# A change to a kernel

A Trainium2 kernel in raw Bass. Each change is traced through the code before it is run; then its result is given, and at the end why.

## The inputs

From the reference program:

~~~python
kernel_name = 'mk_flamingo_gated_d2_seqx_r8_be4e16'
~~~

The reference program's inputs, by name, type and shape:

~~~text
x: float32 [4, 512, 128]
ctx_1024: float32 [4, 77, 128]
mask_SxS2_ik0: int32 [512, 77]
g_xattn: float32 [2]
g_ffn: float32 [2]
L0_xattn_Wq: float32 [128, 128]
L0_xattn_Wkv: float32 [128, 256]
L0_xattn_Wo: float32 [128, 128]
L0_xattn_bo: float32 [128]
L0_ffn_Wr: float32 [128, 8]
L0_ffn_br: float32 [8]
L0_ffn_W1: float32 [8, 128, 256]
L0_ffn_b1: float32 [8, 256]
L0_ffn_W2: float32 [8, 256, 128]
L0_ffn_b2: float32 [8, 128]
L1_xattn_Wq: float32 [128, 128]
L1_xattn_bq: float32 [128]
L1_xattn_Wk: float32 [128, 128]
L1_xattn_bk: float32 [128]
L1_xattn_Wv: float32 [128, 128]
L1_xattn_bv: float32 [128]
L1_xattn_Wo: float32 [128, 128]
L1_xattn_bo: float32 [128]
L1_ffn_w_gate: float32 [8, 128]
L1_ffn_w_gate_proj: float32 [8, 256, 128]
L1_ffn_w_up_proj: float32 [8, 256, 128]
L1_ffn_w_down_proj: float32 [8, 128, 256]
~~~

## The kernel

This version passes the check below. Parts that the changes do not touch are left out, as marked.

~~~python
from contextlib import ExitStack
import concourse.bass as bass
from concourse import mybir
F32 = mybir.dt.float32
F32R = mybir.dt.float32r
BF16 = mybir.dt.bfloat16
I32 = mybir.dt.int32
ALU = mybir.AluOpType
ACT = mybir.ActivationFunctionType
AX = mybir.AxisListType
P = 128
D = 128
LAYERS = 2
NB, SEQ, KEYS = 4, 512, 77
TPB = SEQ // P
NT = NB * TPB
TOKENS = NB * SEQ
# ... lines 18 to 20 left out
KT = 3
KROWS = 103
KSIZE = [min(KROWS, GK - KROWS * j) for j in range(KT)]
NS = KT * GROUPS
SCALE = float(HD) ** -0.5
EPS = 1e-5
E, HID = 8, 256
HC = HID // P
# ... lines 29 to 35 stand in the diff
PARTS = 4
PART_NB = 2
PART_TOKENS = PART_NB * SEQ
TILES = [(PART_TOKENS * CHOICES[p // 2] + E * (P - 1)) // P for p in range(PARTS)]
FIRST = [sum(TILES[:p]) for p in range(PARTS)]
REGION = PART_TOKENS + P
BLOCKS = REGION // P
# ... lines 43 to 48 stand in the diff
C_HM = C_SIN + SEQ
C_HMV = C_HM + HPG
C_U = C_HMV + KT * 32
C_DESC = C_U + P
C_EB = C_DESC + E
C_K128 = C_EB + E
C_LT = C_K128 + EXPERT_BLOCKS
C_J = C_LT + E * E
C_END = C_J + max(TILES)
# ... lines 58 to 64 left out
SCORE_BANKS, RING = 2, 3
AUG_KEY = 32
AT = {
    "results": -30, "stats": -26, "normalise": -25, "bias": 9, "turn": -22, "project": -20, "high": -19, "low": -19,
    "split": -3, "augment": -2, "weigh0": 5, "weigh1": 9, "weigh2": 13, "sums": 13, "den": 15, "widen": 15, "rden": 17,
    "output": 18, "stats2": 19, "normalise2": 23, "turn2": 23, "router": 25, "route_exp": 26, "ranks": 28,
    "plan": 30, "scatter0": 29, "scatter1": 31, "scatter2": 34, "scatter3": 35,
}
MAX_FIRST = -12
MAX_UNITS = [1, 2, 2, 2, 1, 2, 2, 2, 1, 1]
FRONT = {"results", "stats", "normalise", "turn", "project", "high", "low"}
SECOND_FRONT = 6
# ... lines 77 to 83 stand in the diff
KEYS_AT = [-21, LAST + 12]
KEYS_SPREAD_AT = [-18, LAST + 34]
VALUES_AT = [[-2, -1, 0], [LAST + 35, LAST + 37, LAST + 39]]
BLOCKS_AT = [-17, LAST + 37]
SET_UP_AT = -14
MASK_AT = -5
def at_step(n, stage):
    l, b = divmod(n, NB)
    return SECOND * l + (SECOND_FRONT if b == 1 and stage in FRONT else NS * b) + AT[stage]
def due(stage, k):
    return [n for n in range(LAYERS * NB) if at_step(n, stage) == k]
# ... lines 95 to 103 left out
def part_of(n):
    return n // PART_NB
# ... lines 106 to 109 left out
def layer_of(j):
    return int(j >= FIRST[2])
def bcast(ap, axis, n):
    ap = ap.unsqueeze(axis)
    shape = list(ap.shape)
    shape[axis] = n
    return ap.broadcast_to(shape)
def two_layers(nc, x_in, ctx_in, ctxk_in, mask_in, gates_in, w0_in, w1_in, f0_in, f1_in, const_in, aug_in, ids_in, pad_in, out):
    w_in, f_in = [w0_in, w1_in], [f0_in, f1_in]
    with ExitStack() as ctx:
        def sb(name, shape, dt=F32):
            return ctx.enter_context(nc.sbuf_tensor(name, shape, dt))
        def pb(name):
# ... lines 123 to 130 stand in the diff
        cos, sin = cst[:, C_COS:C_COS + SEQ], cst[:, C_SIN:C_SIN + SEQ]
        hm = cst[:, C_HM:C_HM + HPG]
        hmv = cst[:, C_HMV:C_HMV + KT * 32].rearrange("p (j c) -> p j c", j=KT)
        desc, ebase = cst[:, C_DESC:C_DESC + E], cst[:, C_EB:C_EB + E]
        probs = sb("probs", [P, NS, SEQ])
        fw = sb("fw", [P, SLOTS, max(FW)])
# ... lines 137 to 181 left out
        pay = [sb(f"pay{c}", [P, 2 * TPB, PAY]) for c in range(2)]
# ... lines 183 to 199 left out
        slot = [sb(f"slot{c}", [P, NT], I32) for c in range(2)]
# ... lines 201 to 205 left out
        let = sb("let", [P, max(TILES), E])
        ej = sb("ej", [P, max(TILES)])
        kj = sb("kj", [P, max(TILES)])
        bj = sb("bj", [P, max(TILES)])
        meta = [sb(f"meta{p}", [1, 2, TILES[p]], I32) for p in range(PARTS)]
        pad_row = sb("pad_row", [1, E])
        pad_at = [sb(f"pad_at{p}", [1, E], I32) for p in range(PARTS)]
        xt = sb("xt", [P, ROWS, PAY])
        xT = [sb(f"xT{i}", [P, P]) for i in range(2)]
# ... lines 215 to 222 stand in the diff
        ps_t = pb("ps_t")
        ps_n = pb("ps_n")
        ps_d = pb("ps_d")
        up_bank = ps_s
        turn_bank = [ps_n, ps_d]
        vtmp = [yin[0], [probs[:, NS // 2 + j, :] for j in range(KT)]]
        kr2, cxk = yin[0][2][:, 0:NB * KEYS], yin[0][3][:, 0:NB * KEYS]
        ld_x = [sem(f"ld_x{b}") for b in range(NB)]
        ld_m = sem("ld_m")
        ld_i, ld_g = sem("ld_i"), sem("ld_g")
        ld_id, ld_c, ld_k, ld_kv, ld_aug = sem("ld_id"), sem("ld_c"), sem("ld_k"), sem("ld_kv"), sem("ld_aug")
        ld_w = [sem(f"ld_w{l}") for l in range(LAYERS)]
        ld_qk = sem("ld_qk")
        ld_pad = sem("ld_pad")
        s_select = sem("s_select")
        padded = [sem(f"padded{p}") for p in range(PARTS)]
        s_aug, s_tanh, s_const, s_masked = sem("s_aug"), sem("s_tanh"), sem("s_const"), sem("s_masked")
        s_tgbo = sem("s_tgbo")
        ring_full, ring_used = sem("ring_full"), sem("ring_used")
        k_split, k_full, k_even, k_odd, ks_ok = sem("k_split"), sem("k_full"), sem("k_even"), sem("k_odd"), sem("ks_ok")
        pad_ok = sem("pad_ok")
        run_ok = sem("run_ok")
        s_vb = sem("s_vb")
        var1, rstd1_ok, nrm_ok, nrmT_ok, nT_ok = sem("var1"), sem("rstd1_ok"), sem("nrm_ok"), sem("nrmT_ok"), sem("nT_ok")
        rot_ok, q_ok, qh_ok, ql_ok, qspread = sem("rot_ok"), sem("q_ok"), sem("qh_ok"), sem("ql_ok"), [[sem(f"qspread{i}_{g}") for g in range(GROUPS)] for i in range(3)]
        augt_ok, augt_tr, augT_ok = sem("augt_ok"), sem("augt_tr"), sem("augT_ok")
        mask_tr, maskT_ok = sem("mask_tr"), sem("maskT_ok")
        sc_full, exp_ok, pv_ok, nd_ok = sem("sc_full"), sem("exp_ok"), sem("pv_ok"), sem("nd_ok")
        rdx_ok = sem("rdx_ok")
        den_tr, rd_ok, rd_tr, att_ok = sem("den_tr"), sem("rd_ok"), sem("rd_tr"), sem("att_ok")
        xb_ok = sem("xb_ok")
        var2, rstd2_ok, nrm2_ok, pay_tr, nT2_ok = sem("var2"), sem("rstd2_ok"), sem("nrm2_ok"), sem("pay_tr"), sem("nT2_ok")
        pay2_ok = sem("pay2_ok")
        sh_ok, ex_ok, ohs_ok, slot_ok, scattered = sem("sh_ok"), sem("ex_ok"), sem("ohs_ok"), sem("slot_ok"), [sem(f"scattered{n}") for n in range(LAYERS * NB)]
        meta_ok = sem("meta_ok")
# ... lines 258 to 265 stand in the diff
        def pay_rows(n):
            return slice((n % 2) * TPB, (n % 2 + 1) * TPB)
        def score_tile(s):
            return s // GROUPS, s % GROUPS
        class Count:
            def __init__(self, n=0):
                self.n = n
            def next(self):
                self.n += 1
# ... lines 275 to 282 stand in the diff
            return xt[:, j % ROWS, :]
        def return_at(b):
            return RETURN_AT + 3 * b if b < PART_NB else END + b
        @block.sync
        def _(sp):
            sp.dma_start(x[:, 0:TPB, :], x_in[:, 0:TPB, :]).then_inc(ld_x[0], 16)
            sp.dma_start(cst[:, 0:C_FRONT], const_in[:, 0:C_FRONT]).then_inc(ld_id, 16)
            sp.dma_start(cxk[:, :], ctxk_in).then_inc(ld_k, 16)
            sp.dma_start(w[0][:, 0:W_V], w_in[0][:, 0:W_V]).then_inc(ld_qk, 16)
            sp.dma_start(cst[:, C_FRONT:C_END], const_in[:, C_FRONT:C_END]).then_inc(ld_c, 16)
            sp.dma_start(x[:, TPB:2 * TPB, :], x_in[:, TPB:2 * TPB, :]).then_inc(ld_x[1], 16)
            sp.dma_start(w[0][:, W_V:W_END], w_in[0][:, W_V:W_END]).then_inc(ld_w[0], 16)
            sp.dma_start(augf, aug_in).then_inc(ld_aug, 16)
            sp.dma_start(cx4[:, :, :, :], ctx_in).then_inc(ld_kv, 16)
            sp.dma_start(maski[:, :, :], mask_in).then_inc(ld_m, 16)
            for b in range(2, NB):
                sp.dma_start(x[:, b * TPB:(b + 1) * TPB, :], x_in[:, b * TPB:(b + 1) * TPB, :]).then_inc(ld_x[b], 16)
            sp.dma_start(ids[:, :, :], ids_in).then_inc(ld_i, 16)
            sp.dma_start(pad[:, :], pad_in).then_inc(ld_pad, 16)
            def spread_q(n):
                if n >= 3:
                    sp.wait_ge(sc_full, NS * (n - 2))
                for g in range(GROUPS):
                    for half, ready in enumerate((qh_ok, ql_ok)):
                        if g == 0:
                            sp.wait_ge(ready, n + 1)
                        for c in range(2):
                            rows = 64 * c + 32 * half
# ... lines 311 to 320 stand in the diff
                for e in range(E):
                    at = offsets[e]
                    sp.dma_start(routed[p].rearrange("k c -> (k c)")[bass.ds(at, P * PAY)].rearrange("(p c) -> p c", p=P), pad[:, :]).then_inc(padded[p], 16)
            weights_at, rows_from = [{}, {}, {}, {}], [{}, {}, {}, {}]
            def offsets(p, row, t, count, last):
                _, values = nc.values_load_multi_w_load_instructions(
                    meta[p][0:1, row, t:t + count], engines=(mybir.EngineType.SP,), min_val=0, max_val=last,
                    skip_runtime_bounds_check_because="plan clamps it")
                return {t + i: v for i, v in enumerate(values)}
            def load_weights(p, t):
                l, j = p // 2, FIRST[p] + t
                if t == 0:
                    sp.wait_ge(meta_ok, p + 1)
                if t % SLOTS == 0:
                    weights_at[p].update(offsets(p, 0, t, min(SLOTS, TILES[p] - t), (E - 1) * P * FW[l]))
                if j >= SLOTS:
                    sp.wait_ge(f_y, j - SLOTS + 1)
                sp.dma_start(weights_of(j)[:, 0:FW[l]], f_in[l].rearrange("e p f -> (e p f)")[bass.ds(weights_at[p][t], P * FW[l])].rearrange("(p f) -> p f", p=P)).then_inc(w_ld[j % SLOTS], 16)
            def load_rows(p, t):
                j = FIRST[p] + t
# ... lines 341 to 381 stand in the diff
                    for t in range(TILES[p]):
                        if k == TILE_AT[p] + max(-1, t - ROWS_AHEAD):
                            load_rows(p, t)
                for n in due("low", k):
                    spread_q(n)
                    if n == 1:
                        sp.dma_start(w[1][:, :], w_in[1]).then_inc(ld_w[1], 16)
                        dummy_rows()
            sp.wait_ge(o_put, 16 * NB)
        @block.gpsimd
        def _(pool):
            chain = Count()
            def link(ins):
                ins.then_inc(s_pool, 1)
                pool.wait_ge(s_pool, chain.next() + 1)
# ... lines 397 to 408 left out
            def add_q(n):
# ... lines 410 to 412 left out
                nc.gpsimd.tensor_tensor(qr1[:, :], qr1[:, :], qr2[:, :], ALU.add).then_inc(q_ok, 1)
            def add_bias(n):
                l, b = divmod(n, NB)
                pool.wait_ge(s_tgbo, l + 1)
                pool.wait_ge(nrm_ok, n + 1)
                xb = x[:, b * TPB:(b + 1) * TPB, :]
                nc.gpsimd.tensor_tensor(xb, xb, bcast(tgbo[l][:, :], 1, TPB), ALU.add).then_inc(xb_ok, 1)
            def scatter(n, i):
                l, b = divmod(n, NB)
                if i == 0:
                    pool.wait_ge(slot_ok, n + 1)
                    if l:
                        pool.wait_ge(pay2_ok, n - NB + 1)
                for c in range(CHOICES[l]):
# ... lines 427 to 448 stand in the diff
                        add_q(n)
                for n in due("stats", k):
                    power(var1, ve, rstd, rstd1_ok, n)
                for n in due("bias", k):
                    add_bias(n)
                for n in due("stats2", k):
                    power(var2, ve2, rstd2, rstd2_ok, n)
                for n in due("normalise2", k):
                    if n >= NB:
                        second_copy(n)
# ... lines 459 to 466 stand in the diff
            act.dma_start(gates[:, :], gates_in).then_inc(ld_g, 16)
            act.wait_ge(ld_g, 16)
            nc.scalar.activation(tg[:, :], gates[:, :], ACT.Tanh).then_inc(s_tanh, 1)
            act.wait_ge(s_select, 1)
            act.wait_ge(ld_id, 16)
            for c in range(2):
                nc.scalar.activation(select[:, c, :, 2 * c:2 * c + 2, :], bcast(ident.rearrange("p (g r) -> p g r", g=GROUPS), 2, 2), ACT.Copy).then_inc(s_select, 1)
            def copy_nT(n):
                act.wait_ge(nrmT_ok, n + 1)
                nc.scalar.activation(nT[:, :], ps_t[:, :], ACT.Copy).then_inc(nT_ok, 1)
            def high_q(n):
# ... lines 478 to 481 left out
                nc.scalar.activation(qhl[0][n % 2][:, :], qr1[:, :], ACT.Copy).then_inc(qh_ok, 1)
            def copy_augT(n):
# ... lines 484 to 486 left out
                nc.scalar.activation(augT[n % 2][:, :], ps_t[:, :], ACT.Copy).then_inc(augT_ok, 1)
            def exps(n, s):
                j, g = score_tile(s)
                act.wait_ge(sc_full, NS * n + s + 1)
                if n and g == 0:
                    act.wait_ge(pv_ok, KT * (n - 1) + j + 1)
                nc.scalar.activation(probs[0:KSIZE[j], s, :], ps_s[(NS * n + s) % SCORE_BANKS][0:KSIZE[j], :], ACT.Exp, scale=SCALE).then_inc(exp_ok, 1)
            def copy_nd(n):
                act.wait_ge(pv_ok, KT * (n + 1))
                if n:
                    act.wait_ge(att_ok, n)
                nc.scalar.activation(dens[:, :], ps_d[:, :], ACT.Copy).then_inc(nd_ok, 1)
                nc.scalar.activation(nums[:, :], ps_n[:, :], ACT.Copy).then_inc(nd_ok, 1)
            def widen_rd(n):
# ... lines 501 to 503 left out
                nc.scalar.activation(rdx[:, :].rearrange("p (q d) -> p q d", d=HD),
                                     bcast(rd[:, :, :].rearrange("p t h -> p (t h)"), 2, HD), ACT.Copy).then_inc(rdx_ok, 1)
            def copy_nT2(n):
                act.wait_ge(pay_tr, n + 1)
                nc.scalar.activation(nT2[:, :], ps_t[:, :], ACT.Copy).then_inc(nT2_ok, 1)
# ... lines 509 to 514 left out
            def take_keys():
                for g in range(0, GROUPS, 2):
                    act.wait_ge(k_full, g + 1)
                    nc.scalar.activation(ksp[:, g * NB * KEYS:(g + 1) * NB * KEYS], ps_s[0][:, 0:NB * KEYS], ACT.Copy).then_inc(k_even, 1)
# ... lines 519 to 527 left out
            def relu(j):
                act.wait_ge(f_up, j + 1)
                for c in range(HC):
                    last = nc.scalar.activation(hid[j % 2][:, c, :], up_bank[j % 2][:, c * P:(c + 1) * P], ACT.Relu,
                                                bias=weights_of(j)[:, FW[0] - HC + c:FW[0] - HC + c + 1])
                last.then_inc(f_hid, 1)
            def tanh(j):
                act.wait_ge(f_up, j + 1)
                nc.scalar.activation(tanhs[j % 2], up_bank[j % 2][:, 0:HID], ACT.Tanh, scale=0.5).then_inc(f_th, 1)
            def read_turned(p, t):
                j, d = FIRST[p] + t, FIRST[p] + t - LAG_DOWN
                bank = turn_bank[t % 2]
                act.wait_ge(f_bank, turn_step(p, t) + 1)
# ... lines 541 to 549 stand in the diff
                if k == MASK_AT:
                    act.wait_ge(mask_tr, 1)
                    nc.scalar.activation(maskT[:, :], ps_t[:, :], ACT.Copy).then_inc(maskT_ok, 1)
                for n in due("turn", k):
                    copy_nT(n)
                for n in due("high", k):
                    high_q(n)
                    if n == 0:
                        act.wait_ge(ld_aug, 16)
                        nc.scalar.activation(aug[:, :, :].rearrange("p g k -> p (g k)"), augf, ACT.Copy).then_inc(s_aug, 1)
                for n in due("augment", k):
# ... lines 561 to 580 left out
        def _(pe):
# ... lines 582 to 588 left out
            def keys(l):
                pe.wait_ge(ld_w[l] if l else ld_qk, 16)
                pe.wait_ge(ld_k, 16)
                for c in ((W_K,) if l else (W_K, W_KR)):
                    nc.tensor.matmul(ring()[:, 0:NB * KEYS], w[l][:, c:c + D], cxk[:, :], start=True, stop=True).then_inc(ring_full, 1)
            def spread_keys(l):
# ... lines 595 to 597 left out
                for g in range(GROUPS):
                    if l == 0 and g >= 2:
                        pe.wait_ge((k_even, k_odd)[g % 2], 1)
                    bank = (ring() if l else ps_s[g % 2])[:, 0:NB * KEYS]
# ... lines 602 to 604 left out
            def values(l, j):
# ... lines 606 to 609 left out
                bank = ring()
                for b in range(NB):
                    src = cx4[:, b, :, :].rearrange("p h k -> p (h k)")[:, KROWS * j:KROWS * j + KSIZE[j]]
# ... lines 613 to 621 left out
            def project(n):
                pe.wait_ge(nT_ok, n + 1)
                for c in ((W_Q, W_QR) if n < NB else (W_Q,)):
                    nc.tensor.matmul(ring()[:, :], w[n // NB][:, c:c + D], nT[:, :], start=True, stop=True).then_inc(ring_full, 1)
# ... lines 626 to 628 left out
            def scores_for_max(n, u):
# ... lines 630 to 635 left out
                bank = ring()
# ... lines 637 to 640 left out
                nc.tensor.matmul(bank[:, 0:GK], qs[n % 3][:, g, i * P:(i + 1) * P], ks[:, g, b, :], start=not l, stop=True).then_inc(ring_full, 1)
# ... lines 642 to 644 left out
            def scores(n, s):
# ... lines 646 to 654 left out
                bank = ps_s[k % SCORE_BANKS][0:KSIZE[j], :]
                lo, hi = KROWS * j, KROWS * j + KSIZE[j]
                nc.tensor.matmul(bank, ks[:, g, b, lo:hi], qs[n % 3][:, g, :], start=True, stop=False)
                nc.tensor.matmul(bank, aug[:, g, lo:hi], augT[n % 2][:, :], start=False, stop=True).then_inc(sc_full, 1)
            def weigh(n, j):
                l, b = divmod(n, NB)
                pe.wait_ge(exp_ok, NS * n + GROUPS * (j + 1))
                if j == 0:
                    if b == 0:
                        pe.wait_ge(s_vb, KT * (l + 1))
# ... lines 665 to 671 stand in the diff
                        last = nc.tensor.matmul(bank[32 * g:32 * g + 32, :], lhs(g), probs[0:kk, j * GROUPS + g, :],
                                                start=j == 0, stop=j == KT - 1)
                last.then_inc(pv_ok, 1)
            def den_to_tokens(n):
                pe.wait_ge(nd_ok, 2 * n + 1)
# ... lines 677 to 680 left out
            def output(n):
                pe.wait_ge(att_ok, n + 1)
                bank = ring()
# ... lines 684 to 689 left out
            def router(n):
                pe.wait_ge(nT2_ok, n + 1)
                bank = ring()
# ... lines 693 to 695 left out
            def ranks(n):
# ... lines 697 to 700 left out
                bank = ring()
# ... lines 702 to 706 left out
                nc.tensor.matmul(bank[:, 0:TPB * E], ones16[:, :], bcast(run[part_of(n)][:, n % PART_NB, :], 1, TPB), start=False, stop=True).then_inc(ring_full, 1)
            def totals(p):
                pe.wait_ge(run_ok, PART_NB * (p + 1))
                nc.tensor.matmul(ring()[:, 0:E], ones16[:, :], run[p][:, PART_NB, :], start=True, stop=True).then_inc(ring_full, 1)
            def turn_and_down(p, t):
                l, j, d = p // 2, FIRST[p] + t, FIRST[p] + t - LAG_DOWN
                bank = turn_bank[t % 2]
                if t == 0 and p % 2 == 0:
                    pe.wait_ge(exp_ok, NS * NB * (l + 1))
# ... lines 716 to 722 stand in the diff
                    pe.wait_ge(r_ld[j % ROWS], 16 * (j // ROWS + 1))
                    last = nc.tensor.transpose(bank[:, 0:P], rows_of(j)[:, 0:D], ident)
                if t >= LAG_DOWN:
                    pe.wait_ge(f_hid, d + 1)
                    dn0 = 2 * HID if l else HID
                    for c in range(HC):
                        last = nc.tensor.matmul(bank[:, P:P + D], hid[d % 2][:, c, :], weights_of(d)[:, dn0 + c * D:dn0 + (c + 1) * D], start=c == 0, stop=c == HC - 1)
                last.then_inc(f_bank, 1)
            def up(p, j):
                pe.wait_ge(f_xT, j + 1)
                pe.wait_ge(w_ld[j % SLOTS], 16 * (j // SLOTS + 1))
                for c in range(2 * HC if p >= 2 else HC):
                    last = nc.tensor.matmul(up_bank[j % 2][:, c * P:(c + 1) * P], weights_of(j)[:, c * P:(c + 1) * P], xT[j % 2][:, :], start=True, stop=True)
# ... lines 736 to 782 left out
        def _(dve):
            unit, chain = Count(), Count()
            def link(ins):
                ins.then_inc(s_dve, 1)
                dve.wait_ge(s_dve, chain.next() + 1)
# ... lines 788 to 791 left out
            def keys(l):
# ... lines 793 to 795 left out
                if l == 0:
                    nc.vector.tensor_tensor(kr1[:, :].rearrange(shape, b=NB), a.rearrange(shape, b=NB), bcast(cos[:, 0:KEYS], 1, NB),
                                            ALU.mult).then_inc(ring_used, 1)
                    a = ring()[:, 0:NB * KEYS]
                    nc.vector.tensor_tensor(kr2[:, :].rearrange(shape, b=NB), a.rearrange(shape, b=NB), bcast(sin[:, 0:KEYS], 1, NB),
                                            ALU.mult).then_inc(ring_used, 1)
                    dve.wait_ge(ring_used, unit.n)
                    link(nc.vector.tensor_tensor(kr1[:, :], kr1[:, :], kr2[:, :], ALU.add))
                else:
                    nc.vector.tensor_scalar(kr1[:, :], a, wl[:, W_BK:W_BK + 1], None, ALU.add).then_inc(ring_used, 1)
# ... lines 806 to 811 left out
            def values(l, j):
                kk = KSIZE[j]
                if j == 0:
                    dve.wait_ge(ld_w[l], 16)
                    nc.vector.tensor_scalar(tgbo[l][:, :], w[l][:, W_BO:W_BO + D], tg[:, 2 * l:2 * l + 1], None, ALU.mult).then_inc(s_tgbo, 1)
                a = ring()
                if l:
                    dve.wait_ge(pv_ok, KT * NB * l)
# ... lines 820 to 823 left out
                nc.vector.tensor_tensor(dst, vtmp[l][j][0:kk, :].rearrange("p (q c) -> p q c", c=32), bcast(hmv[0:kk, j, :], 1, NB * GROUPS), ALU.mult).then_inc(s_vb, 1)
            def take_keys(l):
                if l:
                    dve.wait_ge(pv_ok, KT * NB * l)
                for g in range(GROUPS) if l else range(1, GROUPS, 2):
                    if l:
                        bank = ring()
                    else:
                        bank = ps_s[1]
                        dve.wait_ge(k_full, g + 1)
                    nc.vector.tensor_copy(ksp[:, g * NB * KEYS:(g + 1) * NB * KEYS], bank[:, 0:NB * KEYS]).then_inc(k_odd, 1)
# ... lines 835 to 846 left out
            def set_up():
# ... lines 848 to 851 left out
                nc.vector.tensor_scalar(augt[1][:, :, AUG_KEY:AUG_KEY + KEYS], maski[:, :, :], 0.0, MASKED, ALU.is_equal, ALU.mult).then_inc(s_masked, 1)
# ... lines 853 to 878 left out
            def rotate(n):
# ... lines 880 to 883 left out
                if n < NB:
                    nc.vector.tensor_tensor(qr1[:, :], a[:, :], cos, ALU.mult).then_inc(ring_used, 1)
                    a = ring()
                    nc.vector.tensor_tensor(qr2[:, :], a[:, :], sin, ALU.mult).then_inc(ring_used, 1)
                    dve.wait_ge(ring_used, unit.n)
                    dve.sem_inc(rot_ok, 1)
                else:
                    nc.vector.tensor_scalar(qr1[:, :], a[:, :], wl[:, W_BQ:W_BQ + 1], None, ALU.add).then_inc(ring_used, 1)
# ... lines 892 to 921 left out
            def weigh_out(n):
                dve.wait_ge(rd_tr, n + 1)
                dve.wait_ge(nd_ok, 2 * n + 2)
                nc.vector.tensor_tensor(att[:, :], ps_t[:, :], nums[:, :], ALU.mult).then_inc(att_ok, 1)
            def residual(n):
# ... lines 927 to 929 left out
                nc.vector.scalar_tensor_tensor(xs(n).rearrange("p t c -> p (t c)"), a[:, :], tg[:, 2 * l:2 * l + 1],
                                               xs(n).rearrange("p t c -> p (t c)"), ALU.mult, ALU.add).then_inc(ring_used, 1)
                dve.wait_ge(ring_used, unit.n)
            def normalise2(n):
                dve.wait_ge(rstd2_ok, n + 1)
                dve.wait_ge(var2, n + 1)
                if n >= 2:
                    dve.wait_ge(scattered[n - 2], 16 * TPB * CHOICES[(n - 2) // NB])
# ... lines 938 to 944 left out
            def choose(n):
# ... lines 946 to 951 left out
                if l == 0:
                    nc.vector.tensor_tensor(shifted[:, :, :], lg[:, :, :], bcast(mx[0][:, :], 2, E), ALU.subtract).then_inc(sh_ok, 1)
                    link(nc.vector.tensor_copy(ohs[:, :, :], oh[0][:, :, :]))
                    src = oh[0]
                else:
                    link(nc.vector.scalar_tensor_tensor(lg2[:, :, :], oh[0][:, :, :], MASKED, lg[:, :, :], ALU.mult, ALU.add))
                    best(lg2, mx[1], oh[1])
                    nc.vector.tensor_tensor(shifted[:, :, 0], mx[1][:, :], mx[0][:, :], ALU.subtract).then_inc(sh_ok, 1)
                    link(nc.vector.tensor_tensor(ohs[:, :, :], oh[0][:, :, :], oh[1][:, :, :], ALU.add))
                    src = ohs
                dve.sem_inc(ohs_ok, 1)
                link(nc.vector.tensor_reduce(tally[:, :], src[:, :, :].rearrange("p t e -> p e t"), AX.X, ALU.add))
                now = run[part_of(n)]
# ... lines 965 to 971 stand in the diff
            def gate_and_slots(n):
# ... lines 973 to 979 stand in the diff
                if l == 0:
                    nc.vector.tensor_reduce(se[:, :], expd[:, :, :], AX.X, ALU.add)
                else:
                    nc.vector.tensor_scalar(re[:, :], se[:, :], 1.0, None, ALU.add)
                link(nc.vector.tensor_tensor(rk[:, :, :], a[:, 0:TPB * E].rearrange("p (t e) -> p t e", t=TPB), bcast(ebase, 1, TPB), ALU.add))
                dve.sem_inc(ring_used, 1)
                nc.vector.reciprocal(ginv[:, :], (re if l else se)[:, :])
                for c in range(CHOICES[l]):
                    last = nc.vector.tensor_tensor(picked[c][:, :, :], rk[:, :, :], oh[c][:, :, :], ALU.mult)
                link(last)
                nc.vector.tensor_scalar(gcol[0], ginv[:, :], scale, 0.5 if l else 1.0, ALU.mult, ALU.mult)
                for c in range(CHOICES[l]):
                    last = nc.vector.tensor_reduce(row[c][:, :], picked[c][:, :, :], AX.X, ALU.add)
                link(last)
                if l:
                    nc.vector.tensor_tensor(gcol[1], gcol[0], se[:, :], ALU.mult)
                for c in range(CHOICES[l]):
                    last = nc.vector.tensor_copy(slot[c][:, now], row[c][:, :])
                last.then_inc(slot_ok, 1)
# ... lines 999 to 1006 stand in the diff
                link(nc.vector.tensor_tensor(cumx[:, :, :], bcast(tiles[:, :], 1, E), cst[:, C_LT:C_LT + E * E].rearrange("p (e f) -> p e f", e=E), ALU.mult))
                link(nc.vector.tensor_reduce(cum[:, :], cumx[:, :, :], AX.X, ALU.add))
                jj = cst[:, C_J:C_J + nt]
                link(nc.vector.tensor_tensor(le[:, 0:nt, :], bcast(cum[:, :], 1, nt), bcast(jj, 2, E), ALU.is_le))
                nc.vector.tensor_tensor(let[:, 0:nt, :], le[:, 0:nt, :], bcast(tiles[:, :], 1, nt), ALU.mult)
                link(nc.vector.tensor_reduce(ej[:, 0:nt], le[:, 0:nt, :], AX.X, ALU.add))
                link(nc.vector.tensor_reduce(kj[:, 0:nt], let[:, 0:nt, :], AX.X, ALU.add))
# ... lines 1014 to 1020 stand in the diff
                nc.vector.scalar_tensor_tensor(silu[j % 2], tanhs[j % 2], 1.0, bank[:, 0:HID], ALU.add, ALU.mult).then_inc(f_silu, 1)
                dve.wait_ge(f_silu, j - FIRST[2] + 1)
                nc.vector.tensor_tensor(hid[j % 2][:, :, :].rearrange("p c t -> p (c t)"), silu[j % 2], bank[:, HID:2 * HID], ALU.mult).then_inc(f_hid, 1)
            def read_turned(p, t):
                j, d = FIRST[p] + t, FIRST[p] + t - LAG_DOWN
                bank = turn_bank[t % 2]
                dve.wait_ge(f_bank, turn_step(p, t) + 1)
# ... lines 1028 to 1039 stand in the diff
                    last = nc.vector.tensor_tensor(dst, dst, yin[c][b], ALU.add)
                    if c < CHOICES[l] - 1:
                        link(last)
                last.then_inc(x_ok, 1)
            for k in STEPS:
                for n, u in max_units(k):
                    maxima(n, u)
                for n in due("den", k):
# ... lines 1048 to 1082 left out
                for n in due("results", k):
                    if n >= NB:
                        add_results(0, n - NB)
                        dve.wait_ge(x_ok, n - NB + 1)
                for n in due("stats", k):
                    front_stats(n)
                for n in due("normalise", k):
# ... lines 1090 to 1096 stand in the diff
                    if p >= 2 and LAG_UP <= t < TILES[p] + LAG_UP:
                        hidden(FIRST[p] + t - LAG_UP)
                for b in range(NB):
                    if k == return_at(b) + 2:
                        add_results(1, b)
def _constants():
    import numpy as np
    c = np.zeros((P, C_END), np.float32)
# ... lines 1105 to 1175 left out
~~~

## The check

Each version is built for the chip and then run in the instruction-level simulator with its race detector on. The run must end, and the outputs must be finite and agree with the reference within bounds. A version can fail by a data race, a semaphore race, a deadlock, NaN or inf, wrong values, a read of memory that it has not written, or a refusal by the build. The simulator fills memory that was never written with NaN and refuses most reads of bytes that still belong to an earlier tile.

## Change 1, to the kernel above

~~~diff
--- before.py
+++ after.py
@@ -29,7 +29,7 @@
 MASKED = -1e30
 CLAMP = 1e25
 SLOTS = 8
-ROWS = 10
+ROWS = 14
 SHORT = 4
 LAG_UP, LAG_DOWN, LAG_OUT = 1, 3, 4
 CHOICES = [1, 2]
@@ -43,6 +43,7 @@
 EXPERT_BLOCKS = PART_TOKENS // P
 DUMMY = E * BLOCKS
 PAY = D + 2
+ROW = [D, PAY]
 FW = [2 * HID + D + HC, 3 * HID]
 NOROW = 1 << 20
 C_ID, C_COS, C_SIN = 0, P, P + SEQ
@@ -77,7 +78,7 @@
 LAST = NS * (NB - 1)
 SECOND = 102
 TILE_AT = [51, 74, SECOND + 51, SECOND + 76]
-WEIGHTS_AHEAD, ROWS_AHEAD = 5, 4
+WEIGHTS_AHEAD, ROWS_AHEAD = 5, 7
 RETURN_AT = TILE_AT[2] + TILES[2] + LAG_OUT + 4
 END = TILE_AT[3] + TILES[3] + LAG_OUT
 STEPS = range(AT["results"], END + 2 * NB + 1)
@@ -123,8 +124,8 @@
             return ctx.enter_context(nc.psum_tensor(name, [P, 512], F32))
         def sem(name):
             return ctx.enter_context(nc.semaphore(name))
-        routed = [nc.dram_tensor(f"routed{p}", (DUMMY * P + P, PAY), F32, kind="Internal").ap() for p in range(PARTS)]
-        expert_out = [nc.dram_tensor(f"expert_out{l}", (CHOICES[l] * TOKENS, D), F32, kind="Internal").ap() for l in range(LAYERS)]
+        routed = [nc.dram_tensor(f"routed{p}", ((DUMMY + (1 if p // 2 else TILES[p])) * P, ROW[p // 2]), F32, kind="Internal").ap() for p in range(PARTS)]
+        expert_out = nc.dram_tensor("expert_out", (CHOICES[1] * TOKENS, D), F32, kind="Internal").ap()
         x = sb("x", [P, NT, D])
         cst = sb("cst", [P, C_END])
         ident = cst[:, C_ID:C_ID + P]
@@ -215,8 +216,7 @@
         hid = [sb(f"hid{i}", [P, HC, P]) for i in range(2)]
         tanhs = [qr1[:, i * HID:(i + 1) * HID] for i in range(2)]
         silu = [qr2[:, i * HID:(i + 1) * HID] for i in range(2)]
-        yb = [sb(f"yb{i}", [P, D]) for i in range(2)]
-        yo = [sb(f"yo{i}", [P, D]) for i in range(SHORT)]
+        gates0 = sb("gates0", [P, NT])
         yin = [[sb(f"yin{b}", [P, SEQ])[:, :] for b in range(NB)], [probs[:, b, :] for b in range(NB)]]
         ps_s = [pb(f"ps_s{i}") for i in range(SCORE_BANKS)]
         ps_a = [pb(f"ps_a{i}") for i in range(RING)]
@@ -258,8 +258,8 @@
         s_dve, s_act, s_pool = sem("s_dve"), sem("s_act"), sem("s_pool")
         w_ld, r_ld = [sem(f"w_ld{i}") for i in range(SLOTS)], [sem(f"r_ld{i}") for i in range(ROWS)]
         f_bank, f_xT, f_up, f_hid = sem("f_bank"), sem("f_xT"), sem("f_up"), sem("f_hid")
-        f_th, f_silu, f_yb, f_y = sem("f_th"), sem("f_silu"), sem("f_yb"), sem("f_y")
-        f_put = [sem(f"f_put{i}") for i in range(SHORT)]
+        f_th, f_silu, f_y = sem("f_th"), sem("f_silu"), sem("f_y")
+        f_put = [sem(f"f_put{i}") for i in range(ROWS)]
         y_ld = [[[sem(f"y_ld{l}_{b}_{c}") for c in range(CHOICES[l])] for b in range(NB)] for l in range(LAYERS)]
         x_ok, o_put = sem("x_ok"), sem("o_put")
         block = ctx.enter_context(nc.Block())
@@ -275,8 +275,8 @@
                 return self.n - 1
         def turn_step(p, t):
             return sum(TILES[q] + LAG_DOWN for q in range(p)) + t
-        def puts_through(j, i):
-            return 16 * len([m for m in range(j) if m % SHORT == i])
+        def puts_of(i, j):
+            return 16 * len(range(i, j, ROWS))
         def weights_of(j):
             return fw[:, j % SLOTS, :]
         def rows_of(j):
@@ -311,10 +311,10 @@
                             sp.dma_start(qs[n % 3][rows:rows + 32, g, :].bitcast(F32), qhl[half][n % 2][32 * g:32 * g + 32, :].bitcast(F32)).then_inc(qspread[n % 3][g], 16)
             def dummy_rows():
                 sp.wait_ge(ld_pad, 16)
-                for p in range(PARTS):
+                for p in range(PART_NB, PARTS):
                     sp.dma_start(routed[p][DUMMY * P:(DUMMY + 1) * P, :], pad[:, :]).then_inc(padded[p], 16)
             def pad_rows(p):
-                sp.wait_ge(pad_ok, p + 1)
+                sp.wait_ge(pad_ok, p - PARTS // 2 + 1)
                 _, offsets = nc.values_load_multi_w_load_instructions(
                     pad_at[p][0:1, :], engines=(mybir.EngineType.SP,), min_val=0, max_val=(DUMMY - 1) * P * PAY,
                     skip_runtime_bounds_check_because="no expert has more rows than a part has tokens")
@@ -341,41 +341,47 @@
                 if t == 0:
                     for n in range(PART_NB * p, PART_NB * (p + 1)):
                         sp.wait_ge(scattered[n], 16 * TPB * CHOICES[p // 2])
-                    sp.wait_ge(padded[p], 16 * (E + 1))
+                    if p // 2:
+                        sp.wait_ge(padded[p], 16 * (E + 1))
                 if t % SLOTS == 0:
-                    rows_from[p].update(offsets(p, 1, t, min(SLOTS, TILES[p] - t), DUMMY * P * PAY))
+                    rows_from[p].update(offsets(p, 1, t, min(SLOTS, TILES[p] - t), (DUMMY + (0 if p // 2 else TILES[p] - 1)) * P * ROW[p // 2]))
                 if j >= ROWS:
-                    sp.wait_ge(f_put[(j - ROWS) % SHORT], puts_through(j - ROWS + 1, (j - ROWS) % SHORT))
-                sp.dma_start(rows_of(j), routed[p].rearrange("k c -> (k c)")[bass.ds(rows_from[p][t], P * PAY)].rearrange("(p c) -> p c", p=P)).then_inc(r_ld[j % ROWS], 16)
-            def load_results(n):
-                l, b = divmod(n, NB)
-                p = part_of(n)
-                if n % PART_NB == 0:
-                    for i in range(SHORT):
-                        sp.wait_ge(f_put[i], puts_through(FIRST[p] + TILES[p], i))
-                    if l:
-                        sp.wait_ge(pv_ok, KT * NB * LAYERS)
-                for c in range(CHOICES[l]):
-                    src = expert_out[l][c * TOKENS + b * SEQ:c * TOKENS + (b + 1) * SEQ, :].rearrange("(t p) d -> p t d", p=P)
-                    if l and not c:
+                    sp.wait_ge(f_put[j % ROWS], puts_of(j % ROWS, j))
+                sp.dma_start(rows_of(j)[:, 0:ROW[p // 2]], tile_rows(p, t)).then_inc(r_ld[j % ROWS], 16)
+            def tile_rows(p, t):
+                size = P * ROW[p // 2]
+                return routed[p].rearrange("k c -> (k c)")[bass.ds(rows_from[p][t], size)].rearrange("(p c) -> p c", p=P)
+            def keep_tile(p, t):
+                j = FIRST[p] + t
+                sp.wait_ge(f_y, j + 1)
+                sp.dma_start(tile_rows(p, t), rows_of(j)[:, 0:D]).then_inc(f_put[j % ROWS], 16)
+            def load_results(b):
+                p = part_of(NB + b)
+                if b % PART_NB == 0:
+                    for i in range(ROWS):
+                        sp.wait_ge(f_put[i], puts_of(i, FIRST[p] + TILES[p]))
+                    sp.wait_ge(pv_ok, KT * NB * LAYERS)
+                for c in range(CHOICES[1]):
+                    src = expert_out[c * TOKENS + b * SEQ:c * TOKENS + (b + 1) * SEQ, :].rearrange("(t p) d -> p t d", p=P)
+                    if not c:
                         sp.wait_ge(x_ok, b + 1)
-                    sp.dma_start(yin[c][b].rearrange("p (t c) -> p t c", c=D), src).then_inc(y_ld[l][b][c], 16)
+                    sp.dma_start(yin[c][b].rearrange("p (t c) -> p t c", c=D), src).then_inc(y_ld[1][b][c], 16)
             def store(b):
                 sp.wait_ge(x_ok, NB + b + 1)
                 sp.dma_start(out[:, b * TPB:(b + 1) * TPB, :], x[:, b * TPB:(b + 1) * TPB, :]).then_inc(o_put, 16)
             for k in STEPS:
                 for p in plans(k):
-                    pad_rows(p)
-                for n in due("results", k):
-                    if n >= NB:
-                        load_results(n - NB)
+                    if p // 2:
+                        pad_rows(p)
                 for b in range(NB):
                     if k == return_at(b):
-                        load_results(NB + b)
+                        load_results(b)
                     if k == return_at(b) + 2:
                         store(b)
                 for p in range(PARTS):
                     planned = at_step(PART_NB * p + PART_NB - 1, "plan")
+                    if p < 2 and LAG_OUT <= k - TILE_AT[p] < TILES[p] + LAG_OUT:
+                        keep_tile(p, k - TILE_AT[p] - LAG_OUT)
                     for t in range(TILES[p]):
                         if k == max(planned, TILE_AT[p] + t - WEIGHTS_AHEAD):
                             load_weights(p, t)
@@ -427,22 +433,33 @@
                     t = b * TPB + i
                     pool.indirect_dma_start(
                         out=routed[part_of(n)], out_offset=bass.IndirectOffsetOnAxis(ap=slot[c][:, t:t + 1], axis=0),
-                        in_=pay[c][:, (b % 2) * TPB + i, :], in_offset=None).then_inc(scattered[n], 16)
+                        in_=pay[c][:, (b % 2) * TPB + i, 0:ROW[l]], in_offset=None).then_inc(scattered[n], 16)
             def second_copy(n):
                 at = pay_rows(n)
                 pool.wait_ge(nrm2_ok, n + 1)
                 if n >= NB + 2:
                     pool.wait_ge(scattered[n - 2], 16 * TPB * CHOICES[1])
                 nc.gpsimd.tensor_copy(pay[1][:, at, 0:D], pay[0][:, at, 0:D]).then_inc(pay2_ok, 1)
-            last_row = [pool.alloc_register(f"last_row{l}") for l in range(LAYERS)]
-            for l in range(LAYERS):
-                pool.reg_mov(last_row[l], CHOICES[l] * TOKENS - 1)
+            last_row = pool.alloc_register("last_row")
+            pool.reg_mov(last_row, CHOICES[1] * TOKENS - 1)
             def put_tile(p, t):
-                l, j = p // 2, FIRST[p] + t
+                j = FIRST[p] + t
                 pool.wait_ge(f_y, j + 1)
                 pool.indirect_dma_start(
-                    out=expert_out[l], out_offset=bass.IndirectOffsetOnAxis(ap=rows_of(j)[:, D:D + 1].bitcast(I32), axis=0),
-                    in_=yo[j % SHORT][:, :], in_offset=None, bounds_check=last_row[l], oob_is_err=False).then_inc(f_put[j % SHORT], 16)
+                    out=expert_out, out_offset=bass.IndirectOffsetOnAxis(ap=rows_of(j)[:, D:D + 1].bitcast(I32), axis=0),
+                    in_=rows_of(j)[:, 0:D], in_offset=None, bounds_check=last_row, oob_is_err=False).then_inc(f_put[j % ROWS], 16)
+            def gather(b):
+                p = part_of(b)
+                if b % PART_NB == 0:
+                    for i in range(ROWS):
+                        pool.wait_ge(f_put[i], puts_of(i, FIRST[p] + TILES[p]))
+                if b == 0:
+                    pool.wait_ge(s_vb, KT)
+                for i in range(TPB):
+                    t = b * TPB + i
+                    pool.indirect_dma_start(
+                        out=yin[0][b][:, i * D:(i + 1) * D], out_offset=None,
+                        in_=routed[p], in_offset=bass.IndirectOffsetOnAxis(ap=slot[0][:, t:t + 1], axis=0)).then_inc(y_ld[0][b][0], 16)
             for k in STEPS:
                 for n in due("project", k):
                     if n < NB:
@@ -459,8 +476,11 @@
                 for i in range(TPB):
                     for n in due(f"scatter{i}", k):
                         scatter(n, i)
+                for n in due("results", k):
+                    if n >= NB:
+                        gather(n - NB)
                 for p, t in tile_steps(k):
-                    if t >= LAG_OUT:
+                    if p >= 2 and t >= LAG_OUT:
                         put_tile(p, t - LAG_OUT)
         @block.scalar
         def _(act):
@@ -541,9 +561,7 @@
                 if t < TILES[p]:
                     nc.scalar.activation(xT[j % 2][:, :], bank[:, 0:P], ACT.Copy).then_inc(f_xT, 1)
                 if t >= LAG_DOWN:
-                    if d >= SHORT:
-                        act.wait_ge(f_put[d % SHORT], puts_through(d - SHORT + 1, d % SHORT))
-                    nc.scalar.activation(yo[d % SHORT][:, :], bank[:, P:P + D], ACT.Copy, scale=rows_of(d)[:, D + 1:D + 2]).then_inc(f_y, 1)
+                    nc.scalar.activation(rows_of(d)[:, 0:D], bank[:, P:P + D], ACT.Copy, scale=rows_of(d)[:, D + 1:D + 2]).then_inc(f_y, 1)
             for k in STEPS:
                 for n, s in score_tiles(k):
                     exps(n, s)
@@ -665,7 +683,7 @@
                     if n:
                         pe.wait_ge(nd_ok, 2 * n)
                     if n == NB:
-                        pe.wait_ge(f_yb, FIRST[2])
+                        pe.wait_ge(f_y, FIRST[2])
                 kk = KSIZE[j]
                 for bank, lhs in ((ps_n, lambda g: vb[0:kk, j, b, 32 * g:32 * g + 32]), (ps_d, lambda g: hmv[0:kk, j, :])):
                     for g in range(GROUPS):
@@ -716,7 +734,7 @@
                     pe.wait_ge(nd_ok, 2 * NB * (l + 1))
                 read = FIRST[p] + max(0, t - 1 - LAG_DOWN)
                 if read:
-                    pe.wait_ge(f_y if l else f_yb, read)
+                    pe.wait_ge(f_y, read)
                 if t < TILES[p]:
                     if FIRST[p] + t - 1 > 0:
                         pe.wait_ge(f_xT, FIRST[p] + max(0, t - 1))
@@ -965,7 +983,7 @@
                 nc.vector.tensor_tensor(now[:, n % PART_NB + 1, :], now[:, n % PART_NB, :], tally[:, :], ALU.add).then_inc(run_ok, 1)
             def label(n):
                 l, b = divmod(n, NB)
-                if n == 0:
+                if n == NB:
                     dve.wait_ge(ld_i, 16)
                 for c in range(CHOICES[l]):
                     nc.vector.tensor_copy(pay[c][:, pay_rows(n), D].bitcast(I32), ids[:, c, b * TPB:(b + 1) * TPB])
@@ -973,7 +991,7 @@
                 l, b = divmod(n, NB)
                 now = slice(b * TPB, (b + 1) * TPB)
                 scale = tg[:, 2 * l + 1:2 * l + 2]
-                gcol = [pay[c][:, pay_rows(n), D + 1] for c in range(2)]
+                gcol = [pay[c][:, pay_rows(n), D + 1] for c in range(2)] if l else [gates0[:, now]]
                 picked, row = (wt, lg2), (slotf, wm)
                 dve.wait_ge(ex_ok, n + 1)
                 a = ring()
@@ -999,8 +1017,9 @@
             def plan(p):
                 l, nt = p // 2, TILES[p]
                 a = ring()
-                link(nc.vector.tensor_tensor(pad_row[:, :], a[0:1, 0:E], ebase[0:1, :], ALU.add))
-                nc.vector.tensor_scalar(pad_at[p][:, :], pad_row[:, :], float(PAY), None, ALU.mult).then_inc(pad_ok, 1)
+                if l:
+                    link(nc.vector.tensor_tensor(pad_row[:, :], a[0:1, 0:E], ebase[0:1, :], ALU.add))
+                    nc.vector.tensor_scalar(pad_at[p][:, :], pad_row[:, :], float(PAY), None, ALU.mult).then_inc(pad_ok, 1)
                 link(nc.vector.tensor_tensor(gt[:, :, :], bcast(a[:, 0:E], 2, EXPERT_BLOCKS), bcast(cst[:, C_K128:C_K128 + EXPERT_BLOCKS], 1, E), ALU.is_gt))
                 dve.sem_inc(ring_used, 1)
                 link(nc.vector.tensor_reduce(tiles[:, :], gt[:, :, :], AX.X, ALU.add))
@@ -1014,7 +1033,7 @@
                 link(nc.vector.tensor_tensor(kj[:, 0:nt], jj, kj[:, 0:nt], ALU.subtract))
                 link(nc.vector.scalar_tensor_tensor(bj[:, 0:nt], ej[:, 0:nt], float(BLOCKS), kj[:, 0:nt], ALU.mult, ALU.add))
                 nc.vector.tensor_scalar(meta[p][0:1, 0, :], ej[0:1, 0:nt], float(E - 1), float(P * FW[l]), ALU.min, ALU.mult)
-                nc.vector.tensor_scalar(meta[p][0:1, 1, :], bj[0:1, 0:nt], float(DUMMY), float(P * PAY), ALU.min, ALU.mult).then_inc(meta_ok, 1)
+                nc.vector.tensor_scalar(meta[p][0:1, 1, :], bj[0:1, 0:nt], float(DUMMY + (0 if l else nt - 1)), float(P * ROW[l]), ALU.min, ALU.mult).then_inc(meta_ok, 1)
             def hidden(j):
                 dve.wait_ge(f_th, j - FIRST[2] + 1)
                 bank = up_bank[j % 2]
@@ -1028,12 +1047,15 @@
                 if t < TILES[p]:
                     nc.vector.tensor_copy(xT[j % 2][:, :], bank[:, 0:P]).then_inc(f_xT, 1)
                 if t >= LAG_DOWN:
-                    nc.vector.tensor_tensor(yb[d % 2][:, :], bank[:, P:P + D], weights_of(d)[:, 2 * HID:2 * HID + D], ALU.add).then_inc(f_yb, 1)
-                    dve.wait_ge(f_yb, d + 1)
-                    if d >= SHORT:
-                        dve.wait_ge(f_put[d % SHORT], puts_through(d - SHORT + 1, d % SHORT))
-                    nc.vector.tensor_scalar(yo[d % SHORT][:, :], yb[d % 2][:, :], rows_of(d)[:, D + 1:D + 2], None, ALU.mult).then_inc(f_y, 1)
+                    nc.vector.tensor_tensor(rows_of(d)[:, 0:D], bank[:, P:P + D], weights_of(d)[:, 2 * HID:2 * HID + D], ALU.add).then_inc(f_y, 1)
             def add_results(l, b):
+                if l == 0:
+                    dve.wait_ge(y_ld[0][b][0], 16 * TPB)
+                    for i in range(TPB):
+                        t = b * TPB + i
+                        last = nc.vector.scalar_tensor_tensor(x[:, t, :], yin[0][b][:, i * D:(i + 1) * D], gates0[:, t:t + 1], x[:, t, :], ALU.mult, ALU.add)
+                    last.then_inc(x_ok, 1)
+                    return
                 dst = xs(b).rearrange("p t c -> p (t c)")
                 for c in range(CHOICES[l]):
                     dve.wait_ge(y_ld[l][b][c], 16)
@@ -1090,7 +1112,8 @@
                     front_normalise(n)
                 for n in due("normalise2", k):
                     normalise2(n)
-                    label(n)
+                    if n >= NB:
+                        label(n)
                 for p, t in tile_steps(k):
                     if p < 2 and t < TILES[p] + LAG_DOWN:
                         read_turned(p, t)
~~~

### Trace

1. The hunks, in order.
- Constants: ROWS 10 to 14, new `ROW = [D, PAY]` = [128, 130], ROWS_AHEAD 4 to 7.
- DRAM: `routed[p]` becomes 128 wide for p<2 with DUMMY+TILES[p] blocks. `expert_out` becomes one tensor, for layer 1.
- SBUF and semaphores: `yb` and `yo` go, `gates0` comes. `f_yb` goes, and `f_put` grows to 14.
- SP: dummy and pad rows only for p>=2, `keep_tile` writes tiles back into `routed`, and `load_results` serves layer 1 only.
- Pool: scatter of `0:ROW[l]`, `put_tile` from `rows_of(j)`, new `gather`.
- ACT: layer 1 results go into `rows_of(d)`.
- PE: waits on `f_yb` become waits on `f_y`.
- DVE: `label` for layer 1 only, gates in `gates0`, pad offsets only if l, a new clamp in `plan`, results in place, and a gated add in `add_results(0, b)`.

2. Numbers: PART_TOKENS = 1024, REGION = 1152, BLOCKS = 9, DUMMY = 72. TILES = (1024+1016)//128 = 15 for p<2 and (2048+1016)//128 = 23 after. FIRST = 0, 15, 30, 53. `routed[0]` has 87·128 rows. The clamp is block 86, and (86+1)·128·128 ends exactly at the tensor's end. Offsets are at most 1,409,024, below 2^24, so fp32 holds them exactly. For p>=2 the clamp stays at 72 of 73 blocks. Bounds hold.

3. Do two tiles of layer 0 share a block, now that tiles are written back? Real tiles have e<8 and distinct blocks e·9+k. Past the last real tile, `ej` is 8 and `kj` is j minus the total, so `bj` = 72, 73 and so on, distinct and within 86. `keep_tile` of one tile and `load_rows` of a later one are disjoint.

4. Is the write-back ordered after its own load? `keep_tile` waits `f_y >= j+1`. DVE raises f_y after the `f_bank` wait, and PE waited `r_ld` before its transpose. The load has landed by then, and the transpose of tile d lies three turn steps earlier on PE, whose matmuls finish in program order. Writing `rows_of(d)[:, 0:D]` in place is therefore safe on DVE, and on ACT for p>=2, where the scale column D+1 is not overwritten.

5. The row ring: load j waits `f_put[j % 14] >= puts_of(j % 14, j)`. j=14 gives range(0,14,14), so 16, the put of tile 0. j=29 gives range(1,29,14), so 32, the puts of tiles 1 and 15. j=30 gives range(2,30,14), so 32, both from SP; only afterwards can Pool increment the same semaphore for tile 30. Each slot has one put in flight, so no early count from a second DMA can satisfy a wait. The final waits, `puts_of(0, 15)` = 32 and `puts_of(1, 15)` = 16, cover tiles 0, 14 and 1.

6. Can SP block itself? Load j=14 is at step 51+7 = 58, and tile 0 is kept at 55. Load j=29 is at 81, and tile 15 is kept at 78. Load j=44 is at 160, and Pool puts tile 30 at 157. `keep_tile` at step k needs the DVE work of step k-1. The layer 0 tiles end at 92. Printed code shows no cycle.

7. `gather(b)` runs at the results steps: 72, 78, 96, 108. Part 0 is kept by 69 and part 1 by 92. DVE's add in the same step waits for `y_ld[0][b][0] >= 64`, four DMAs of 16. Pool has no power, add_q or scatter work due at those steps before the gather, so no circle forms there.

8. The gather writes `yin[0][b]`, which aliases `vtmp[0]`, `kr2` and `cxk`. Pool waits `s_vb >= KT`, covering `vtmp[0]`. PE's layer 1 `keys` read of `cxk` is at step 48, before the part 1 tiles whose f_put Pool awaits. `slot[0]` is rewritten only after DVE has seen y_ld. `load_results(b)` waits `x_ok >= b+1` before refilling `yin[0][b]`.

9. Arithmetic: previously gate·(y+b) was scattered and added. Now y+b is stored, and `scalar_tensor_tensor` does y·gates0+x with a [P,1] scalar. `gcol[0]` is `gates0[:, now]`, written by DVE in `gate_and_slots` for n<4. The result is the same. All operands are in SBUF and legal.

10. Padding counts: `pad_ok` rises only for p=2 and 3, and the wait p-2+1 is 1, then 2. `padded` reaches 16·9 with the dummy row block. `label` waits ld_i at n=4, its new first call. Columns D and D+1 of `pay` are not read by the 0:128 scatter of layer 0. These agree.

11. Space: `xt` grows by 4·130·4 = 2080 bytes, `yb` and `yo` free 3072, and `gates0` takes 64 before padding. Printed semaphores come to roughly 150, against the 256 on the core, of which some are reserved.

12. Who writes every byte that `load_rows` reads for p<2? The scatters write exactly 1024 rows per part, one per token. A load takes 128 whole rows of a block. An expert with, say, 130 rows uses blocks 0 and 1, and block 1 has only 2 written rows. Formerly `pad_rows(p)` wrote 128 rows past each expert's count, and `dummy_rows` wrote block 72. Both now skip p<2: `for p in range(PART_NB, PARTS)` and `if p // 2: pad_rows(p)`. Even the wait on `padded` is gone. So 126 rows of that block are Internal DRAM bytes that nothing has written.

13. Can an input avoid this? The loop loads 15 tiles, 1920 rows, of a part with 1024 written rows. At least 896 loaded rows are unwritten in each part. Blocks from 72 on have no writer at all before their load; `keep_tile` writes them only afterwards. The unwritten read is certain.

14. Might it be harmless? NaN rows enter `xt`, and `nc.tensor.transpose` sends them to a PSUM bank. If transpose mode moves data only, NaN stays in its own token columns through up, relu and down, lands back in its own rows, and the gather never fetches those. If the transpose is evaluated as the product `in.T @ identity`, NaN times zero spoils whole tiles. The Trainium skill, in its TensorE page, gives the product form and does not say how a NaN passes. Either way NaN exists on the way, and a read of unwritten memory has taken place.

15. Weighing: ring, write-back, gather and gate order all close. What remains is the read of never-written `routed[0]` and `routed[1]` rows, met at the first part 0 tile whose expert count leaves a partial block, or at latest a dummy tile. The check names such a read as a failure, and it comes before any NaN in an output. The forecast is that this read stops the version. A pass remains possible if the simulator lets DMA carry NaN rows and the transpose confines them.

Verdict before the run: it reads memory that it has not written, or goes out of bounds (chance of passing: 38 in 100).

### Result

The version produced NaN or inf.

~~~text
NonfiniteError: routed0 has 10624 nan elements, 64.84375%
~~~

## Trying a fix

Step 12 found this fault. The 10624 NaN elements are 83 rows of 128 columns, and 64.84375% makes the read 16384 elements, one 128-row block of `routed0`. Only 45 of its rows had been written. Restored padding must use layer 0's narrower row and cover every dummy block.

~~~diff
--- before.py
+++ after.py
@@ -312,14 +312,15 @@
             def dummy_rows():
                 sp.wait_ge(ld_pad, 16)
-                for p in range(PART_NB, PARTS):
-                    sp.dma_start(routed[p][DUMMY * P:(DUMMY + 1) * P, :], pad[:, :]).then_inc(padded[p], 16)
+                for p in range(PARTS):
+                    for i in range(1 if p // 2 else TILES[p]):
+                        sp.dma_start(routed[p][(DUMMY + i) * P:(DUMMY + i + 1) * P, :], pad[:, 0:ROW[p // 2]]).then_inc(padded[p], 16)
             def pad_rows(p):
-                sp.wait_ge(pad_ok, p - PARTS // 2 + 1)
+                sp.wait_ge(pad_ok, p + 1)
                 _, offsets = nc.values_load_multi_w_load_instructions(
-                    pad_at[p][0:1, :], engines=(mybir.EngineType.SP,), min_val=0, max_val=(DUMMY - 1) * P * PAY,
+                    pad_at[p][0:1, :], engines=(mybir.EngineType.SP,), min_val=0, max_val=(DUMMY - 1) * P * ROW[p // 2],
                     skip_runtime_bounds_check_because="no expert has more rows than a part has tokens")
                 for e in range(E):
                     at = offsets[e]
-                    sp.dma_start(routed[p].rearrange("k c -> (k c)")[bass.ds(at, P * PAY)].rearrange("(p c) -> p c", p=P), pad[:, :]).then_inc(padded[p], 16)
+                    sp.dma_start(routed[p].rearrange("k c -> (k c)")[bass.ds(at, P * ROW[p // 2])].rearrange("(p c) -> p c", p=P), pad[:, 0:ROW[p // 2]]).then_inc(padded[p], 16)
             weights_at, rows_from = [{}, {}, {}, {}], [{}, {}, {}, {}]
             def offsets(p, row, t, count, last):
@@ -342,6 +343,5 @@
                     for n in range(PART_NB * p, PART_NB * (p + 1)):
                         sp.wait_ge(scattered[n], 16 * TPB * CHOICES[p // 2])
-                    if p // 2:
-                        sp.wait_ge(padded[p], 16 * (E + 1))
+                    sp.wait_ge(padded[p], 16 * (E + (1 if p // 2 else TILES[p])))
                 if t % SLOTS == 0:
                     rows_from[p].update(offsets(p, 1, t, min(SLOTS, TILES[p] - t), (DUMMY + (0 if p // 2 else TILES[p] - 1)) * P * ROW[p // 2]))
@@ -372,6 +372,5 @@
             for k in STEPS:
                 for p in plans(k):
-                    if p // 2:
-                        pad_rows(p)
+                    pad_rows(p)
                 for b in range(NB):
                     if k == return_at(b):
@@ -1018,7 +1017,6 @@
                 l, nt = p // 2, TILES[p]
                 a = ring()
-                if l:
-                    link(nc.vector.tensor_tensor(pad_row[:, :], a[0:1, 0:E], ebase[0:1, :], ALU.add))
-                    nc.vector.tensor_scalar(pad_at[p][:, :], pad_row[:, :], float(PAY), None, ALU.mult).then_inc(pad_ok, 1)
+                link(nc.vector.tensor_tensor(pad_row[:, :], a[0:1, 0:E], ebase[0:1, :], ALU.add))
+                nc.vector.tensor_scalar(pad_at[p][:, :], pad_row[:, :], float(ROW[l]), None, ALU.mult).then_inc(pad_ok, 1)
                 link(nc.vector.tensor_tensor(gt[:, :, :], bcast(a[:, 0:E], 2, EXPERT_BLOCKS), bcast(cst[:, C_K128:C_K128 + EXPERT_BLOCKS], 1, E), ALU.is_gt))
                 dve.sem_inc(ring_used, 1)
~~~

Each expert's last partial block is filled past its count, and all 15 possible dummy blocks are written. The first load of each layer 0 part waits for 16·(8+15) = 368, so write-backs also follow the padding. The largest pad offset is 9088·128, whose 128 rows still fit before DUMMY. No on-chip space is added. The new risks are SP registers held longer by `keep_tile` while pad offsets load, and a race that the early stop hid. Chance of passing: 82 in 100.

The patched version stopped with an error in the simulator.

~~~text
RuntimeError: Attempt to update semaphore #225 f_put2 in software dma but it must start at 0 and instead its value is 32
~~~

### A second try, on top of the first

The first fault is gone: the run passed the NaN read, and a second fault that it hid now shows. `f_put2` reads 32 when a software DMA first updates it. SP's `keep_tile` raised it for tiles 2 and 16, 16 each, since both are 2 modulo 14. Tile 30 has the same remainder, and Pool's `put_tile` uses the same semaphore. The Trainium skill's DMA page asks for a dedicated semaphore that is 0 at its first DMA use. Change 1 set this off by moving layer 0's puts to SP while both layers kept `f_put`. Each layer needs its own set. Semaphore 225 is `f_put2`, 25 more of the kernel's semaphores come after it, and the core has 256, so 14 more would not fit. Two sets of seven keep the total. Since rows live 14 tiles, each issuer must then wait for the put seven tiles back.

~~~diff
--- before.py
+++ after.py
@@ -260,5 +260,5 @@
         f_bank, f_xT, f_up, f_hid = sem("f_bank"), sem("f_xT"), sem("f_up"), sem("f_hid")
         f_th, f_silu, f_y = sem("f_th"), sem("f_silu"), sem("f_y")
-        f_put = [sem(f"f_put{i}") for i in range(ROWS)]
+        f_put = [[sem(f"f_put{l}_{i}") for i in range(ROWS // 2)] for l in range(LAYERS)]
         y_ld = [[[sem(f"y_ld{l}_{b}_{c}") for c in range(CHOICES[l])] for b in range(NB)] for l in range(LAYERS)]
         x_ok, o_put = sem("x_ok"), sem("o_put")
@@ -276,6 +276,12 @@
         def turn_step(p, t):
             return sum(TILES[q] + LAG_DOWN for q in range(p)) + t
-        def puts_of(i, j):
-            return 16 * len(range(i, j, ROWS))
+        def put_sem(j):
+            return f_put[layer_of(j)][j % (ROWS // 2)]
+        def wait_put(engine, j):
+            engine.wait_ge(put_sem(j), 16 * ((j - FIRST[2] * layer_of(j)) // (ROWS // 2) + 1))
+        def wait_part(engine, p):
+            end = FIRST[p] + TILES[p]
+            for j in range(end - ROWS // 2, end):
+                wait_put(engine, j)
         def weights_of(j):
             return fw[:, j % SLOTS, :]
@@ -347,5 +353,5 @@
                     rows_from[p].update(offsets(p, 1, t, min(SLOTS, TILES[p] - t), (DUMMY + (0 if p // 2 else TILES[p] - 1)) * P * ROW[p // 2]))
                 if j >= ROWS:
-                    sp.wait_ge(f_put[j % ROWS], puts_of(j % ROWS, j))
+                    wait_put(sp, j - ROWS)
                 sp.dma_start(rows_of(j)[:, 0:ROW[p // 2]], tile_rows(p, t)).then_inc(r_ld[j % ROWS], 16)
             def tile_rows(p, t):
@@ -355,10 +361,11 @@
                 j = FIRST[p] + t
                 sp.wait_ge(f_y, j + 1)
-                sp.dma_start(tile_rows(p, t), rows_of(j)[:, 0:D]).then_inc(f_put[j % ROWS], 16)
+                if j >= ROWS // 2:
+                    wait_put(sp, j - ROWS // 2)
+                sp.dma_start(tile_rows(p, t), rows_of(j)[:, 0:D]).then_inc(put_sem(j), 16)
             def load_results(b):
                 p = part_of(NB + b)
                 if b % PART_NB == 0:
-                    for i in range(ROWS):
-                        sp.wait_ge(f_put[i], puts_of(i, FIRST[p] + TILES[p]))
+                    wait_part(sp, p)
                     sp.wait_ge(pv_ok, KT * NB * LAYERS)
                 for c in range(CHOICES[1]):
@@ -445,12 +452,13 @@
                 j = FIRST[p] + t
                 pool.wait_ge(f_y, j + 1)
+                if j >= FIRST[2] + ROWS // 2:
+                    wait_put(pool, j - ROWS // 2)
                 pool.indirect_dma_start(
                     out=expert_out, out_offset=bass.IndirectOffsetOnAxis(ap=rows_of(j)[:, D:D + 1].bitcast(I32), axis=0),
-                    in_=rows_of(j)[:, 0:D], in_offset=None, bounds_check=last_row, oob_is_err=False).then_inc(f_put[j % ROWS], 16)
+                    in_=rows_of(j)[:, 0:D], in_offset=None, bounds_check=last_row, oob_is_err=False).then_inc(put_sem(j), 16)
             def gather(b):
                 p = part_of(b)
                 if b % PART_NB == 0:
-                    for i in range(ROWS):
-                        pool.wait_ge(f_put[i], puts_of(i, FIRST[p] + TILES[p]))
+                    wait_part(pool, p)
                 if b == 0:
                     pool.wait_ge(s_vb, KT)
~~~

Only SP raises the first seven semaphores and only Pool the others, so Pool's start at 0. The new waits keep one put in flight on each, and an uncounted increment follows the counted ones. Load 30 still waits for tile 16's put, through the layer 0 set. The total stays at 14, and each wait refers to a put issued earlier on its path. A fault in layer 1, not reached so far, is the main remaining risk. Chance of passing: 85 in 100.

The patched version passed the check.

The run confirms both repairs together, not each new wait, and the patched version was not run on a chip. It cures both faults. Given up are layer 0's skipped padding and any overlap of a put with the put seven tiles back. "all 15 possible dummy blocks" is false: 1024 rows need at least 8 real tiles, so `bj` reaches only blocks 72 to 78, and the other 8 blocks per part are padded needlessly.

## Why change 1 failed

Two rules decide the case. The first is the check's: never-written memory holds NaN, so a whole-tile load may fetch only rows with a writer. Before the change, `pad_rows(p)`, `dummy_rows` and the `padded` wait protected the loads of every part.

The second is stated by the run: a semaphore updated by a software DMA must start at 0. The Trainium skill's DMA page asks the same of a semaphore used for DMA. Before the change Pool issued the puts of both layers, so SP's hardware DMAs never raised `f_put`. The order between the two issuers, which step 5 traced, does not meet this rule: every SP put had landed, and the count was still not 0.

Chip harm from the first fault is unclear. The gather takes only written slots, and stale rows stay in their own token columns in the matmuls. Whether a stale NaN would spread through the transpose stays open here, since the first run stopped at the load.

The trace in hindsight. Steps 12 and 13 decided the first stop and hold: skipped padding and at least 896 unwritten rows loaded per part. The trace expected a report of an unwritten read; the simulator reported the same read as NaN in the DRAM source. Step 14's "NaN rows enter `xt`" did not happen, since the run stopped at the read of `routed0`.

The trace named no second fault, yet there was one. Step 5 saw that SP and Pool raise the same `f_put` semaphores and asked only whether the counts were ordered, not whether Pool's software DMA may start on a used semaphore.

Steps 7 and 8 touch partly left-out Pool and PE code; the patched version's pass raises no objection to them, but no run tested them alone.

To carry over. When a change removes padding writes to an Internal DRAM buffer, compare the rows scattered with the rows that whole-tile loads fetch, partial blocks and dummy tiles included, even if later code never uses the extra rows. When it moves some of a stream's DMAs to another issuer, check that each semaphore of a software DMA is still 0 at its first use, not only that the counts are ordered.
